# A change to a kernel

A Trainium2 kernel in raw Bass. Each change is traced through the code before it is run; then its result is given, and at the end why.

## The inputs

From the reference program:

~~~python
kernel_name = 'mk_gnn_preln_d4_gnn_r16_2e2a41'
~~~

The reference program's inputs, by name, type and shape:

~~~text
x: float32 [625, 768]
src: int32 [10000]
dst: int32 [10000]
edge_type_3: int32 [10000]
node_type_3: int32 [625]
L0_gnn_W1: float32 [768, 2048]
L0_gnn_a1_src: float32 [4, 512]
L0_gnn_a1_dst: float32 [4, 512]
L0_gnn_b1: float32 [2048]
L0_gnn_W2: float32 [2048, 768]
L0_gnn_a2_src: float32 [1, 768]
L0_gnn_a2_dst: float32 [1, 768]
L0_gnn_b2: float32 [768]
L1_gnn_W1: float32 [768, 2048]
L1_gnn_att_src1: float32 [4, 512]
L1_gnn_att_dst1: float32 [4, 512]
L1_gnn_b1: float32 [2048]
L1_gnn_W2: float32 [2048, 768]
L1_gnn_att_src2: float32 [1, 768]
L1_gnn_att_dst2: float32 [1, 768]
L1_gnn_b2: float32 [768]
L2_gnn_node_emb: float32 [3, 128]
L2_gnn_w_rel1: float32 [3, 896, 896]
L2_gnn_w_root1: float32 [896, 896]
L2_gnn_b1: float32 [896]
L2_gnn_w_rel2: float32 [3, 896, 768]
L2_gnn_w_root2: float32 [896, 768]
L2_gnn_b2: float32 [768]
L2_gnn_w_rel3: float32 [3, 768, 768]
L2_gnn_w_root3: float32 [768, 768]
L2_gnn_b3: float32 [768]
L3_gnn_W1: float32 [768, 768]
L3_gnn_a_src1: float32 [8, 96]
L3_gnn_a_dst1: float32 [8, 96]
L3_gnn_b1: float32 [768]
L3_gnn_W2: float32 [768, 768]
L3_gnn_a_src2: float32 [1, 768]
L3_gnn_a_dst2: float32 [1, 768]
L3_gnn_b2: float32 [768]
~~~

## The kernel

This version passes the check below. Parts that the changes do not touch are left out, as marked.

~~~python
import numpy as np
import concourse.bass as bass
from concourse import mybir
from contextlib import ExitStack
F32, F32R, F16, BF16 = mybir.dt.float32, mybir.dt.float32r, mybir.dt.float16, mybir.dt.bfloat16
U16, I32 = mybir.dt.uint16, mybir.dt.int32
ALU, ACT, AX = mybir.AluOpType, mybir.ActivationFunctionType, mybir.AxisListType
N, D, E, R, TD = 625, 768, 10000, 3, 128
NT = 5
P = N // NT
NP = 628
HC = NP // 2
ET = E // P
EG = 2
NG = ET // EG
SLOTS = 2 * EG
KW = 125
NW = R * N // KW
NB = 16
SP2 = N + 1
BANK = 512
BANKS = 8
STAGED, SPLIT = 3 * 384, 5 * 384
LOADS = 4
WMAX = 384
SLOPE, EPS, ABSENT, FLOOR = 0.2, 1e-5, -1e37, -1e30
PASSES = ((0, 0), (0, 1), (1, 0))
EARLY_K = 4
FIRST_MATRIX = {3: ("project", 3, 0, 384)}
EXACT = 4096.0
CLONES = 2
GAT_HEADS = {0: (4, 512), 1: (4, 512), 3: (8, 96)}
RGCN_IN = {1: 7, 2: 7, 3: 6}
RGCN_CHUNKS = {1: ((0, 384), (384, 256), (640, 256)), 2: ((0, 384), (384, 384)), 3: ((0, 384), (384, 384))}
SCRATCH = 512
class Signals:
    def __init__(self, sems, known):
        self.sems, self.known, self.counts, self.seen = sems, known, dict.fromkeys(sems, 0), {}
    def up(self, name, *key, by=1):
        self.counts[name] += by
        self.seen[key] = (name, self.counts[name])
        return self.sems[name], by
    def same(self, key, *other):
        self.seen[other] = self.seen[key]
    def at(self, *key):
        name, value = self.known.get(key, (next(iter(self.sems)), 1))
        return self.sems[name], value
def groups(w):
    return ((0, 4, 256), (4, 1, 256)) if w <= 256 else ((0, 2, BANK), (2, 2, BANK), (4, 1, BANK))
def tick(l, h, t, lag=3):
    if t == 0:
        yield ("mask_rows", l, h, 0)
    if 0 <= t < NT:
        yield ("score_rows", l, h, t)
    if t + 1 < NT:
        yield ("mask_rows", l, h, t + 1)
    if 1 <= t <= NT:
        yield ("softmax", l, h, t - 1)
    if lag <= t < NT + lag:
        yield ("attention_T", l, h, t - lag)
def rows_of(s):
    yield ("rows", s)
    yield ("rows_lo", s)
    yield ("dots", s)
def wide_heads(l):
    heads = 4
    def chunk(h, i):
        return ("project", l, 2 * h + i, 256)
    def scored(h, d):
        yield ("mask_rows", l, h, d)
        yield ("score_rows", l, h, d)
        if d:
            yield ("softmax", l, h, d - 1)
    if l == 0:
        tiles = [(h, i, k) for h, i in ((0, 0), (0, 1), (1, 0)) for k in range(6)]
        def k_tile():
            h, i, k = tiles.pop(0)
            yield ("part", chunk(h, i), k, k + 1)
            yield ("split", chunk(h, i), k + 1)
            if h == 0 and k == 5:
                yield ("rows", chunk(h, i))
# ... lines 82 to 180 left out
def gat_steps(l):
    heads, dh = GAT_HEADS[l]
    if l == 3:
        yield ("project", l, 0, 384)
        yield from rows_of(("project", l, 0, 384))
        yield ("part", ("project", l, 1, 384), 0, 2)
        yield from (("score_sum", l, 0), ("spread", l, 0), ("scores", l, 0), ("mask_rows", l, 0, 0))
        yield ("project", l, 1, 384)
        yield ("split", ("project", l, 1, 384), 1)
        for t in range(heads * NT + 3):
            h, d = t // NT, t % NT
            if h < heads:
                yield ("score_rows", l, h, d)
                if d == 1 and h + 1 < heads:
                    yield ("score_sum", l, h + 1)
                if d == NT - 1 and h + 1 < heads:
                    yield ("scores", l, h + 1)
            if t + 1 < heads * NT:
                yield ("mask_rows", l, (t + 1) // NT, (t + 1) % NT)
            if h > 1 and d == 2:
                yield ("elu_sum", l, h - 2, 0)
            if 0 < t <= heads * NT:
                yield ("softmax", l, (t - 1) // NT, (t - 1) % NT)
            if h > 1 and d == 2:
                yield ("elu_high", l, h - 2, 0)
            if t == 2:
                yield from rows_of(("project", l, 1, 384))
            if t >= 3:
                yield ("attention_T", l, (t - 3) // NT, (t - 3) % NT)
            if d == 2 and h + 1 < heads:
                yield ("spread", l, h + 1)
            if h and d == 4:
                yield ("aggregate", l, h - 1, 0)
            if h > 1 and d == 0:
                yield ("aggregate_rest", l, h - 2, 0)
            if h > 1 and d == 1:
                yield ("elu", l, h - 2, 0)
        h = heads - 1
        yield from (("aggregate", l, h, 0), ("aggregate_rest", l, h, 0), ("elu", l, h, 0), ("elu_sum", l, h, 0), ("elu_high", l, h, 0))
    else:
        yield from wide_heads(l)
    h = heads
    for c in range(3):
        yield ("project2", l, c, 256)
        yield from rows_of(("project2", l, c, 256))
    yield from (("score_sum", l, h), ("spread", l, h), ("scores", l, h))
    lag = 2 if l == 3 else 3
    for t in range(NT + lag):
        yield from tick(l, h, t, lag)
        if l == 1 and t == 5:
            yield ("split", ("relation", 1, 0, 0, 384), 0)
        if t >= 4:
            yield ("output", l, t - 4)
            if t > 4 and l != 3:
                yield ("norm_T", l + 1, t - 5)
    for d in range(NT + lag - 4, NT):
        yield ("output", l, d)
    if l != 3:
        yield ("norm_T", l + 1, NT - 2)
        yield ("norm_T", l + 1, NT - 1)
def rgcn_steps():
    yield ("embed",)
    for i in (1, 2, 3):
        for c, (f0, w) in enumerate(RGCN_CHUNKS[i]):
            for r in range(R):
                yield ("relation", i, c, r, w)
                yield ("rows", ("relation", i, c, r, w))
                yield ("rows_lo", ("relation", i, c, r, w))
                if i == 1 and c == 0:
                    if r == 0:
                        for k in range(R):
                            yield ("degrees", k)
                    for d in range(NT):
                        yield ("mean_T", r, d)
            if i < 3:
                for f in range(w // 128):
                    yield ("combine", i, c, f)
                    for r in range(R):
                        yield ("relation_sum", i, c, f, r)
            else:
                yield ("combine_rows", c)
                for d in range(NT):
                    yield ("combine_tile", c, d)
                    yield ("row_part", c, d)
                    if c and d:
                        yield ("norm_T", 3, d - 1)
    first = FIRST_MATRIX[3]
    yield ("early", first)
    yield ("norm_T", 3, NT - 1)
    yield ("late", first)
    yield ("split", first, 1)
def steps():
    yield ("split", ("project", 0, 0, 256), 0)
    yield ("touches",)
    for d in range(2):
        yield ("load_x", d)
    yield ("bounds",)
    for d in range(2, NT):
        yield ("load_x", d)
    for d in range(NT):
        yield ("norm_T", 0, d)
    yield from gat_steps(0)
    yield from gat_steps(1)
    yield from rgcn_steps()
    yield ("graph_again",)
    yield from gat_steps(3)
def weight_tiles(I):
    out, begun = {}, dict.fromkeys(FIRST_MATRIX.values(), EARLY_K)
    def begin(s, tiles):
        if s in FIRST_MATRIX.values():
            out["early", s] = tiles[:EARLY_K]
    for l, (heads, dh) in GAT_HEADS.items():
        w1, w2 = I[f"W1_{l}"], I[f"W2_{l}"]
        rows = 128 if l < 3 else 96
        for step in gat_steps(l):
            s, part = (step[1], step[2:]) if step[0] == "part" else (step, None)
            if s[0] == "project":
                c, w = s[2:]
                tiles = [(w1[128 * k:128 * k + 128, c * w:c * w + w], 128, w) for k in range(6)]
            if s[0] == "project2":
                c, w = s[2:]
                tiles = [(w2[rows * k:rows * k + rows, c * w:c * w + w], rows, w)
                         for k in range(heads * dh // rows)]
            if s[0] in ("project", "project2"):
                begin(s, tiles)
                k0, k1 = part or (begun.get(s, 0), len(tiles))
                out[step] = tiles[k0:k1]
                begun[s] = k1
    for s in rgcn_steps():
        if s[0] == "relation":
            _, i, c, r, w = s
            f0 = RGCN_CHUNKS[i][c][0]
            tiles = [(I[f"rel_{i}"][r, 128 * k:128 * k + 128, f0:f0 + w], 128, w) for k in range(RGCN_IN[i])]
            begin(s, tiles)
            out[s] = tiles[begun.get(s, 0):]
        if s[0] == "combine":
            _, i, c, f = s
            f0 = RGCN_CHUNKS[i][c][0] + 128 * f
            out[s] = [(I[f"root_{i}"][128 * k:128 * k + 128, f0:f0 + 128], 128, 128) for k in range(RGCN_IN[i])]
        if s[0] == "combine_rows":
            f0, w = RGCN_CHUNKS[3][s[1]]
            out[s] = [(I["root_3"][128 * k:128 * k + 128, f0:f0 + w], 128, w) for k in range(RGCN_IN[3])]
    return out, begun
def build(nc, I, out, known):
    ctx = ExitStack()
    with ctx:
        STEPS = list(steps())
# ... lines 328 to 338 left out
        def ring(columns):
            wide = next(first_tile[s] for s in STEPS if s[0] == "relation")
            at_col, before = [], []
            for n in range(len(W)):
                size = 256 if n < wide else WMAX
                i = (n if n < wide else n - wide) % (columns // size)
                at_col.append(i * size)
                over = [m for m in range(max(0, n - 16), n)
                        if at_col[m] < i * size + size and i * size < at_col[m] + (256 if m < wide else WMAX)]
                before.append(over[-1] if over else None)
            return at_col, before
        stage_col, stage_before = ring(STAGED)
        pair_col, pair_before = ring(SPLIT)
        def staged(n):
            _, rows, w = W[n]
            return stage[:rows, stage_col[n]:stage_col[n] + w]
        def pair(n, part, w=None):
            _, rows, width = W[n]
            return pairs[:rows, part, pair_col[n]:pair_col[n] + (w or width)]
# ... lines 358 to 387 left out
        sems = {n: ctx.enter_context(nc.semaphore(n)) for n in names + dmas}
        G = Signals(sems, known)
        up, at = G.up, G.at
        base = -(-nc.sbuf_base // 32) * 32
        def sb(name, shape, dt, off):
            off = -(-off // 32) * 32
            return nc.alloc_sbuf_tensor_at(name, shape, dt, offset=base + off)
        tile_b = 2 * NP * 4
        XB = sb("XB", [128, 7, 2, NP], F32R, 0)
        o1 = 7 * tile_b
        XA = sb("XA", [128, 9, 2, NP], F32R, o1)
        og = o1 + 9 * tile_b
        def sg(name, shape, dt, size):
            nonlocal og
            t = sb(name, shape, dt, og)
            og += -(-size // 32) * 32
            return t
        Hg = sg("Hg", [P, NT, 2, 1024], F32R, NT * 2 * 1024 * 4)
        AT = sg("AT", [P, NT, 2, NP], F32R, NT * 2 * NP * 4)
        oprob = og
        prob = sg("prob", [P, NT, NP], F32, NT * NP * 4)
        lnc = sg("lnc", [P, NT, NP], F32, NT * NP * 4)
        asb = sg("asb", [P, 2, NP], F32, 2 * NP * 4)
        ab = sg("ab", [P, 2, 2, WMAX], F32, 4 * WMAX * 4)
        mx = sg("mx", [P, NT], F32, 32)
        den = sg("den", [P, NT], F32, 32)
        rden = sg("rden", [P, NT], F32, 32)
        asp = sg("asp", [P, 2, 8, NT], F32, 2 * 8 * NT * 4)
        asq = sg("asq", [P, 2, NT], F32, 2 * NT * 4)
        ad8 = sg("ad8", [P, 2, NT], F32, 2 * NT * 4)
        asad = sg("asad", [P, 2, 2, NT], F32, 4 * NT * 4)
        b2b = sb("b2b", [P, D], F32, og)
        full = sg("full", [P, NT, 256], F32, NT * 1024)
        ojunk = og
        junk = sg("junk", [P, 2, WMAX], BF16, 4 * WMAX)
        cg_in = sb("cg_in", [P, NT, NP], U16, oprob)
        cw_again = sb("cw_again", [P, 2, NP], F32, oprob + NT * NP * 2)
        ol = o1 + 7 * tile_b
        MT = sb("MT", [128, R, NT, NP], F32R, ol); ol += R * NT * NP * 4
        Hl = sb("Hl", [128, NT, R, 2, WMAX], F32R, ol); ol += NT * R * 2 * WMAX * 4
        cr_in = sb("cr_in", [P, NT, R * N], U16, 0)
        mean = sb("mean", [P, NT, NP], F32, NT * R * N * 2)
        ol = oprob + 3 * tile_b + 2048
        def sl(name, shape, dt, size):
            nonlocal ol
            t = sb(name, shape, dt, ol)
            ol += -(-size // 32) * 32
            return t
        pick = sl("pick", [128, CLONES, NP], F32, CLONES * NP * 4)
        node32 = sl("node32", [128, NP], I32, NP * 4)
        degrees = sl("degrees", [128, R, NP], F32, R * NP * 4)
        scaled = sl("scaled", [128, 2, NP], F32, 2 * NP * 4)
# ... lines 440 to 442 left out
        def sc(name, shape, dt, size):
            nonlocal oc
            t = sb(name, shape, dt, oc)
            oc += -(-size // 32) * 32
            return t
        CW = R * N + 1
# ... lines 449 to 489 left out
        def sa(name, shape, dt, size):
            nonlocal oa
            t = sb(name, shape, dt, oa)
            oa += -(-size // 32) * 32
            return t
        stage = sa("stage", [128, STAGED], F32, STAGED * 4)
# ... lines 496 to 529 left out
        x_scr = nc.dram_tensor("x_scratch", [3, N, D], F32).ap()
        cr_scr = nc.dram_tensor("relation_counts", [N * R, N], U16).ap()
        deg_scr = nc.dram_tensor("relation_degrees", [N * R], F32).ap()
        cn_scr = nc.dram_tensor("edge_counts", [N, NP], U16).ap()
        ps = ctx.enter_context(nc.psum_tensor("ps", [128, BANKS * BANK], F32))
        fill_of, place, user = {}, [], {}
        def slot(q):
            s0 = place[q] * BANK
            return ps[:, s0:min(s0 + 2 * BANK, BANKS * BANK)]
        def halves(q, rows, n=HC):
            return slot(q).rearrange("p (c n) -> p c n", c=2)[:rows, :, :n]
        def pitched(q):
            return slot(q)[:P, :NT * 128].rearrange("p (j c) -> p j c", j=NT)[:, :, :P]
        def h2(ap):
            return ap.rearrange("p (c n) -> p c n", c=2)
        def source(s):
            if s[0] == "project":
                return [(XB, k, 128) for k in range(6)]
            if s[0] == "project2":
                if s[1] == 3:
                    return [(XA, k, 96) for k in range(8)]
                return [(XA, k, 128) if k < 9 else (XB, k - 9, 128) for k in range(16)]
            return [((XB if s[1] == 2 else XA), k, 128) for k in range(RGCN_IN[s[1]])]
        def source_ready(s, k):
            if s[0] == "project":
                return ("input lo", s[1], NT - 1)
            if s[0] == "project2":
                return ("x2 lo", s[1], k) if s[1] == 3 else ("x2 lo", s[1], k // 4, k % 4)
            if s[1] == 1:
                return ("embed lo",) if k == 6 else ("input lo", 2, NT - 1)
            c = next(c for c, (f0, w) in enumerate(RGCN_CHUNKS[s[1] - 1]) if f0 <= 128 * k < f0 + w)
            return ("stage lo", s[1] - 1, c, k - RGCN_CHUNKS[s[1] - 1][c][0] // 128)
        def row_dest(s, s0, n, part, w):
            if s[0] == "project":
                c0 = s[2] * w % 1024
                return Hg[:, s0:s0 + n, part, c0:c0 + w]
            if s[0] == "project2":
                return Hg[:, s0:s0 + n, part, s[2] * w:s[2] * w + w]
            return Hl[:rows_in(s, s0), s0:s0 + n, s[3], part, :w]
        def copied(s):
            return s[0] == "project" and s[-1] == 256
        def psum_rows(q, n, pitch, w, rows=P):
            return slot(q)[:rows, :n * pitch].rearrange("p (n c) -> p n c", n=n)[:, :, :w]
        def rows_in(s, t):
            return P + CLONES if s[0] == "relation" and t == NT - 1 else P
        def att_of(l, h):
            return XB if l == 3 and h % 2 else AT
        gat_projects = [s[1] for s in STEPS if s[0] == "rows" and s[1][0] in ("project", "project2")]
        narrow_projects = [s for s in gat_projects if s[0] == "project" and s[-1] == 256]
        def pieces(s):
            if s[0] == "project" and s[1] == 3:
                return [(4 * s[2] + i, 96 * i, 96) for i in range(4)]
            return [(s[2] if s[0] == "project2" else s[2] % 2, 0, s[3])]
        def last_piece(s):
            _, l, h = s
            heads = GAT_HEADS[l][0]
            if h == heads:
                return ("project2", l, 2, 256)
            return ("project", l, 2 * h + 1, 256) if l < 3 else ("project", l, h // 4, 384)
# ... lines 589 to 603 left out
        def agg_key(l, h, f):
            return (l, h, f) if l < 3 else (l, h)
        def x2_place(l, h, f):
            if l == 3:
                return XA, h
            i = 4 * h + f
            return (XA, i) if i < 9 else (XB, i - 9)
        block = ctx.enter_context(nc.Block())
        @block.tensor
        def _(pe):
# ... lines 614 to 631 left out
            for s in STEPS:
# ... lines 633 to 692 left out
                elif kind in ("attention_T", "mean_T"):
                    M = prob if kind == "attention_T" else mean
# ... lines 695 to 868 left out
                elif kind == "combine_tile":
# ... lines 870 to 876 left out
                        q = acquire("combine_tile", c, d, r, banks=1)
# ... lines 878 to 887 left out
        def _(sp):
            loaded, parted = [0], 0
            def load_weights(upto):
                while loaded[0] < min(upto, len(W)):
                    n = loaded[0]
                    ap = W[n][0]
                    if stage_before[n] is not None:
                        sp.wait_ge(*at("weights lo", stage_before[n]))
                    sp.dma_start(staged(n), ap).then_inc(
                        *up(f"weight_in{n % LOADS}", "weights in", n, by=16))
                    loaded[0] += 1
            sp.dma_start(gdst32[:, :], I["dst"]).then_inc(*up("edges_in", "targets in", by=16))
            sp.dma_start(edge32[:, :, :], I["edges"]).then_inc(*up("edges_in", "edges in", by=16))
            for s in STEPS:
                if s[0] == "count" and s[1] >= 0:
                    w = s[1]
                    sp.wait_ge(*at("relation counts", w))
                    sp.dma_start(cr_scr[KW * w:KW * w + KW, :], cr[:, w % 2, :N]).then_inc(
                        *up(f"counts_out{w % 2}", "counts out", w, by=16))
                    if w % 3 == 2:
                        d = w // 3
                        sp.wait_ge(*at("counts out", w))
                        sp.wait_ge(*at("counts out", w - 1))
                        sp.dma_start(cr_back[:, d, :].rearrange("p (r n) -> p r n", r=R),
                                     cr_scr[R * P * d:R * P * d + R * P, :].rearrange("(p r) n -> p r n", r=R)).then_inc(
# ... lines 913 to 920 left out
                if s[0] == "graph":
                    d = s[1]
                    sp.wait_ge(*at("edge counts", d))
                    sp.dma_start(cn_scr[P * d:P * d + P, :], cn[:, d % 2, :]).then_inc(
                        *up(f"graph_out{d % 2}", "graph out", d, by=16))
                parted = max(parted, split_limit(s))
                load_weights(next((n for n in range(len(W)) if stage_before[n] is not None and stage_before[n] >= parted),
                                  len(W)))
            for d in (NT - 2, NT - 1):
                sp.wait_ge(*at("graph out", d))
            for w in (NW - 2, NW - 1):
                sp.wait_ge(*at("counts out", w))
        @block.gpsimd
        def _(pool):
            split = [0]
            def split_lo(upto):
                while split[0] < min(upto, len(W)):
                    n = split[0]
                    pool.wait_ge(*at("weights hi", n))
                    nc.gpsimd.tensor_tensor(pair(n, 1), staged(n), pair(n, 0).bitcast(F32), ALU.subtract).then_inc(
                        *up("weights_lo", "weights lo", n))
                    split[0] += 1
# ... lines 943 to 954 left out
            def root(n):
# ... lines 956 to 968 left out
                nc.gpsimd.tensor_tensor(nb[:, b, :], nb[:, b, :], rstd[:, b, :], ALU.mult).then_inc(
                    *up("norm_scale", "norm shift", n))
            def log_mask(again, d, whole, b):
                pool.wait_ge(*at("log counts", again, d))
                nc.gpsimd.tensor_tensor(lnc[:, d, :N], lnc[:, d, :N], whole[:, b, :N], ALU.add).then_inc(
                    *up("log_mask", "mask", again, d))
            for s in STEPS:
# ... lines 976 to 985 left out
                    pool.wait_ge(*at("x in", i))
                    nc.gpsimd.tensor_tensor(xl[:, i % 2, :], xl[:, i % 2, :], b2b[:, :], ALU.add).then_inc(
                        *up("x_bias", "x and bias", i))
                elif kind == "graph":
                    d = s[1]
                    pool.wait_ge(*at("edge counts", d))
                    nc.gpsimd.tensor_scalar(lnc[:, d, :N], cn[:, d % 2, :N], 0.0, ABSENT, ALU.is_equal,
                                            ALU.mult).then_inc(*up("pool_step", "absent", False, d))
                    pool.wait_ge(*at("absent", False, d))
                    pool.wait_ge(*at("self loops", d))
                    nc.gpsimd.tensor_scalar(lnc[:, d, P * d:P * d + P], diag[:, d % 2, :], 0.0, ABSENT, ALU.is_equal,
                                            ALU.mult).then_inc(*up("pool_step", "absent self", d))
                    pool.wait_ge(*at("absent self", d))
                    log_mask(False, d, cw, 1 - d % 2)
                elif kind == "graph_again":
                    for d in range(NT):
                        log_mask(True, d, cw_again, d % 2)
                elif kind == "embed":
                    nc.gpsimd.iota(rii[:, :], pattern=[[0, 1]], base=0, channel_multiplier=1).then_inc(
                        *up("pool_step", "relation ids"))
                    nc.gpsimd.iota(node32[:, :], pattern=[[1, NP]], base=0, channel_multiplier=0).then_inc(
                        *up("pool_step", "node ids"))
                if s in norm_of:
                    root(norm_order[norm_of[s]])
        @block.scalar
        def _(act):
            A = nc.scalar.activation
            split = [0]
            def split_hi(upto):
                while split[0] < min(upto, len(W)):
                    n = split[0]
                    act.wait_ge(*at("weights in", n))
                    if pair_before[n] is not None:
                        act.wait_ge(*at("weights used", pair_before[n]))
                    A(pair(n, 0), staged(n), ACT.Copy).then_inc(
                        *up("weights_hi", "weights hi", n))
                    split[0] += 1
# ... lines 1023 to 1039 left out
            def load_vectors(i):
                s = gat_projects[i]
                if i >= 2:
                    act.wait_ge(*at("vectors read", i - 2))
                w = s[3]
                for v, name in enumerate(("a1", "a2")[s[0] == "project2"] + x for x in ("src", "dst")):
                    src = I[f"{name}_{s[1]}"][s[2] * w:s[2] * w + w]
                    act.dma_start(ab[:, i % 2, v, :w], src.partition_broadcast(P)).then_inc(
                        *up(f"att_vec{i % 2}", "vectors in", i, v, by=16))
            def store_x(i, ap, dst):
                act.dma_start(dst, ap).then_inc(*up(f"x_out{i % 2}", "x stored", i, by=16))
            def norm_rows(n, x_ap):
                b = n % 2
                act.wait_ge(*at("norm shift", n))
                l, d = norm_list[n]
                if l:
                    act.wait_ge(*at("filled", "norm_T", *norm_list[n - 1]))
                A(hn[:, :] if l else h_first[:, d], x_ap, ACT.Relu, bias=nb[:, b, :], scale=rstd[:, b, :]).then_inc(
                    *up("norm_rows", "norm rows", *norm_list[n]))
# ... lines 1059 to 1073 left out
            def log_self(d):
                b, wb = d % 2, 1 - d % 2
                act.wait_ge(*at("edge counts", d))
                if d >= 2:
                    act.wait_ge(*at("mask", False, d - 2))
                A(cw[:, wb, :N], cn[:, b, :N], ACT.Ln, bias=tiny[:, :]).then_inc(
                    *up("log_counts", "log edges", d))
                act.wait_ge(*at("self loops", d))
                act.wait_ge(*at("log edges", d))
                A(cw[:, wb, P * d:P * d + P], diag[:, b, :], ACT.Ln, bias=tiny[:, :]).then_inc(
                    *up("log_counts", "log counts", False, d))
            def log_counts(again, d, whole):
                act.wait_ge(*at("at least one", again, d))
                A(whole[:, d % 2, :N], whole[:, d % 2, :N], ACT.Ln).then_inc(
                    *up("log_counts", "log counts", again, d))
            def transposed_hi(s, dest, name):
                d = s[-1]
                act.wait_ge(*at("filled", *s))
                A(dest[:P, 0:NT, 0, P * d:P * d + P], pitched(fill_of[s]), ACT.Copy).then_inc(
                    *up("att_hi", name + " hi", *s[1:]))
            act.dma_start(b1t[:, :16], I["b1_0"]).then_inc(*up("bias_in", "b1 in", 0, by=16))
            for d in range(NT):
                act.dma_start(x_first[:, d], I["x"][P * d:P * d + P, :]).then_inc(
                    *up(f"x_first{d}", "x in", d, by=16))
            for s in STEPS:
# ... lines 1099 to 1106 left out
                elif kind == "count" and s[1] >= 0:
# ... lines 1108 to 1110 left out
                    if w >= 2:
                        act.wait_ge(*at("counts out", w - 2))
                    A(cr[:, w % 2, :].rearrange("p (c n) -> p c n", c=2), halves(q, P, SP2 // 2), ACT.Copy,
                      accum_out=deg[:, w:w + 1]).then_inc(*up("count_rows", "relation counts", w))
                    G.same(("relation counts", w), "free", q)
                elif kind == "graph":
                    log_self(s[1])
                elif kind == "norm_T":
                    l, d = s[1:]
                    X = XA if l == 2 else XB
# ... lines 1121 to 1162 left out
                elif kind == "attention_T":
# ... lines 1164 to 1173 left out
                    if (l, h, d) == (1, 4, NT - 1):
                        act.dma_start(nti[:, :], I["node_type"].partition_broadcast(R)).then_inc(
                            *up("small_in", "types in", by=16))
                        act.dma_start(emf[:, :], I["emb"]).then_inc(*up("small_in", "emb in", by=16))
                elif kind == "mean_T":
                    r, d = s[1:]
# ... lines 1180 to 1217 left out
                elif kind == "output":
                    l, d = s[1:]
                    i = xr[s]
                    if (l, d) == (1, 0):
                        act.wait_ge(*at("filled", "rows", ("project2", 1, 2, 256), 1))
                        act.wait_ge(*at("counts out", NW - 1))
                        act.wait_ge(*at("counts out", NW - 2))
                        act.dma_start(cr_in[:, :, :].rearrange("p t (r n) -> p t r n", r=R),
                                      cr_scr.rearrange("(t p r) n -> p t r n", p=P, r=R)).then_inc(
# ... lines 1227 to 1245 left out
                elif kind == "combine":
# ... lines 1247 to 1255 left out
                    else:
                        act.wait_ge(*at("stage lo", *combine_list[n - 2][1:]))
                    A(h2(rl[:, n % 2, :]), halves(q, 128), ACT.Identity, bias=b1t[:, bcol:bcol + 1]).then_inc(
                        *up("stage_root", "stage root", *s[1:]))
                    G.same(("stage root", *s[1:]), "free", q)
                elif kind == "relation_sum":
                    _, i, c, f, r = s
                    if r == R - 1:
                        act.wait_ge(*at("stage sum", i, c, f))
                        X, xi = (XB if i == 1 else XA), RGCN_CHUNKS[i][c][0] // 128 + f
                        n = combine_order["combine", i, c, f]
                        A(X[:, xi, 0, :], rl[:, n % 2, :], ACT.Relu).then_inc(*up("x2_hi", "stage hi", i, c, f))
                elif kind == "combine_rows":
                    if s[1] == 0:
                        act.wait_ge(*at("stage lo", 2, 1, 2))
                        act.dma_start(b3b[:, :], I["b3_3"].partition_broadcast(P)).then_inc(
                            *up("bias2_in", "b3 in", by=16))
                        load_x(xr["row_part", 0, 0])
                elif kind == "row_part":
                    c, d = s[1:]
                    i = xr[s]
                    if (c, d) != (1, NT - 1):
                        load_x(i + 1)
                    if c == 0:
                        act.wait_ge(*at("x added", i))
                        store_x(i, xo[:, i % 2, :384], x_scr[1, P * d:P * d + P, :384])
                    else:
                        norm_rows(norm_order[(3, d)], xo[:, i % 2, :])
                        store_x(i, xo[:, i % 2, :], x_scr[2, P * d:P * d + P, :])
                elif kind == "graph_again":
                    act.wait_ge(*at("filled", "combine_tile", 1, NT - 1, R - 1))
                    act.wait_ge(*at("graph out", NT - 2))
                    act.wait_ge(*at("graph out", NT - 1))
                    act.dma_start(cg_in[:, :, :], cn_scr.rearrange("(t p) n -> p t n", p=P)).then_inc(
                        *up("graph_in", "graph in", by=16))
                    act.dma_start(b1t[:96, :8], I["b1_3"]).then_inc(*up("bias_in", "b1 in", 3, by=16))
                    load_vectors(len(gat_projects) - 5)
                    for d in range(NT):
                        log_counts(True, d, cw_again)
            for b in range(2):
                act.wait_ge(*at("x stored", len(xr_keys) - 1 - b))
        @block.vector
        def _(dve):
            V = nc.vector
            last_tile = None
            junks, picks_done = [0], [0]
            def stats(n, x_ap):
                b = n % 2
                if n >= 2:
                    dve.wait_ge(*at("norm scale", n - 2))
                for i in range(2):
                    V.bn_stats(bns[:, b, i, :], x_ap[:, 384 * i:384 * i + 384]).then_inc(
                        *up("dve_step", "half stats", n, i))
                dve.wait_ge(*at("half stats", n, 1))
                V.bn_aggr(mv[:, b, :], bns[:, b, :, :].rearrange("p a c -> p (a c)")).then_inc(
                    *up("norm_stats", "norm stats", n))
            bound_steps = iter(range(50))
            def step(instruction):
                key = ("bounds step", next(bound_steps))
                instruction.then_inc(*up("bounds_step", *key))
                dve.wait_ge(*at(*key))
            def minus_hi(out_ap, whole, hi_ap):
                return V.tensor_tensor(out_ap, whole, hi_ap.bitcast(F32), ALU.subtract)
            def finish_tile():
                nonlocal last_tile
                if last_tile is not None:
                    X, xi, m, b, hi, lo = last_tile
                    dve.wait_ge(*at(*hi))
                    if lo[0] == "stage lo":
                        V.scalar_tensor_tensor(out=X[:, xi, 1, :], in0=rl[:, b, :], scalar=0.0,
                                               in1=X[:, xi, 0, :].bitcast(F32), op0=ALU.max,
                                               op1=ALU.subtract).then_inc(*up("x2_lo", *lo))
                    else:
                        minus_hi(X[:m, xi, 1, :], rl[:m, b, :], X[:m, xi, 0, :]).then_inc(*up("x2_lo", *lo))
                last_tile = None
            def transposed_lo(s, dest, name):
                d = s[-1]
                dve.wait_ge(*at(name + " hi", *s[1:]))
                c = slice(P * d, P * d + P)
                minus_hi(dest[:P, 0:NT, 1, c], pitched(fill_of[s]), dest[:P, 0:NT, 0, c]).then_inc(
                    *up("att_lo", name + " lo", *s[1:]))
                G.same((name + " lo", *s[1:]), "free", fill_of[s])
            def sum_relations(d):
                b = d % 2
                dve.wait_ge(*at("counts back", d))
                if d >= 2:
                    dve.wait_ge(*at("graph out", d - 2))
                    dve.wait_ge(*at("mask", False, d - 2))
                T = V.tensor_tensor
                T(cn[:, b, :N], cr_back[:, d, :N], cr_back[:, d, N:2 * N], ALU.add).then_inc(
                    *up("edge_sums", "two relations", d))
                dve.wait_ge(*at("two relations", d))
                T(cn[:, b, :N], cn[:, b, :N], cr_back[:, d, 2 * N:3 * N], ALU.add).then_inc(
                    *up("edge_sums", "edge counts", d))
                dve.wait_ge(*at("edge counts", d))
                dve.wait_ge(*at("ident"))
                T(diag[:, b, :], cn[:, b, P * d:P * d + P], ident[:P, :P], ALU.add).then_inc(
# ... lines 1353 to 1355 left out
            def pick_columns(out_of, rows, n):
                for j in range(CLONES):
                    k = picks_done[0]
                    picks_done[0] += 1
                    if k >= 2:
                        dve.wait_ge(*at("pick", k - 2))
                    V.tensor_tensor_reduce(out=picked[:n, k % 2, :N], in0=rows, in1=pick[:n, j, :N], scale=1.0,
                                           scalar=0.0, op0=ALU.mult, op1=ALU.add, accum_out=out_of(j)).then_inc(
                        *up("stage_step", "pick", k))
                return "pick", picks_done[0] - 1
            def count_columns(r):
                if r == 0:
                    V.memset(MT[:, :, :, N:NP].bitcast(F32), 0.0).then_inc(*up("mean_step", "MT pad"))
                    dve.wait_ge(*at("counts in"))
                for d in range(NT):
                    counts = cr_in[:, d, N * r:N * r + N]
# ... lines 1372 to 1375 left out
                dve.wait_ge(*at(*last))
                V.tensor_scalar(column[:, :, :], column[:, :, :], -EXACT, 0.0, ALU.add, ALU.max).then_inc(
                    *up("mean_step", "beyond", r))
                dve.wait_ge(*at("beyond", r))
                V.tensor_scalar(mean[:, :, N:N + 1], column[:, :, 0:1], EXACT, None, ALU.min).then_inc(
                    *up("mean_step", "first clone", r))
                dve.wait_ge(*at("first clone", r))
                V.scalar_tensor_tensor(out=mean[:, :, N + 1:N + 2], in0=mean[:, :, N:N + 1], scalar=once[:P, :],
                                       in1=column[:, :, 1:2], op0=ALU.mult, op1=ALU.add).then_inc(
                    *up("mean_step", "rows ready", "mean_T", r, 0))
                for d in range(1, NT):
                    G.same(("rows ready", "mean_T", r, 0), "rows ready", "mean_T", r, d)
            def score_pads(again):
                V.memset(asb[:, :, N:NP], 0.0).then_inc(*up("graph", "score pad", again))
                V.memset(lnc[:, :, N:NP], FLOOR).then_inc(*up("graph", "mask pad", again))
                dve.wait_ge(*at("mask pad", again))
            def mask_again():
                score_pads(True)
                for d in range(NT):
                    V.tensor_scalar(lnc[:, d, :N], cg_in[:, d, :N], 0.0, ABSENT, ALU.is_equal, ALU.mult).then_inc(
                        *up("graph", "absent", True, d))
                    if d >= 2:
                        dve.wait_ge(*at("mask", True, d - 2))
                    V.tensor_scalar(cw_again[:, d % 2, :N], cg_in[:, d, :N], 1.0, None, ALU.max).then_inc(
                        *up("graph", "at least one", True, d))
            V.memset(cn[:, :, N:NP], 0).then_inc(*up("graph", "cn pad"))
            V.memset(repeats[:, :, N:NP], 0.0)
            V.memset(tiny[:, :], -1.0 / FLOOR)
            V.memset(ones16[:, :], 1.0).then_inc(*up("repeats", "ones"))
            V.memset(AT[:, :, :, N:NP].bitcast(F32), 0.0).then_inc(*up("graph", "AT pad"))
            score_pads(False)
            for s in STEPS:
                kind = s[0]
                if kind not in ("mask_rows", "score_rows", "softmax", "attention_T", "aggregate", "elu", "elu_high", "combine", "relation_sum", "part",
                                "split", "early", "late", "spread") or (kind == "attention_T" and s[1] < 3):
                    finish_tile()
                if kind == "load_x":
                    i = xr[s]
                    dve.wait_ge(*at("x in", i))
                    stats(s[1], x_first[:, s[1]])
                elif kind == "norm_T":
                    l, d = s[1:]
                    X = XA if l == 2 else XB
# ... lines 1419 to 1536 left out
                    def note(instruction):
                        key = ("repeat", next(n))
                        instruction.then_inc(*up("repeat_step", *key))
                        dve.wait_ge(*at(*key))
# ... lines 1541 to 1709 left out
                elif kind == "embed":
# ... lines 1711 to 1714 left out
                    for j in range(CLONES):
                        V.tensor_scalar(pick[:, j, :], scaled[:, 0, :], pick_id[:, j:j + 1], None,
                                        ALU.is_equal).then_inc(*up("embed", "pick rows", j))
                    dve.wait_ge(*at("emb in"))
                    V.tensor_copy(ntf[:, :], nti[:, :]).then_inc(*up("embed", "types float"))
                    V.memset(nth[:, N:NP].bitcast(F32), 0.0).then_inc(*up("embed", "types pad"))
                    dve.wait_ge(*at("relation ids"))
                    V.tensor_copy(rid[:, :], rii[:, :]).then_inc(*up("embed", "ids float"))
                    V.tensor_copy(emh[:, 0, :], emf[:, :]).then_inc(*up("embed", "emb hi"))
                    dve.wait_ge(*at("emb hi"))
                    minus_hi(emh[:, 1, :], emf[:, :], emh[:, 0, :])
                    V.tensor_scalar(nth[:, :N], ntf[:, :], rid[:, :], None, ALU.is_equal).then_inc(
                        *up("embed", "types"))
                    dve.wait_ge(*at("types"))
# ... lines 1729 to 1739 left out
                elif kind == "relation_sum":
# ... lines 1741 to 1751 left out
                    if r == 0:
                        dve.wait_ge(*at("stage root", i, c, f))
                    else:
                        dve.wait_ge(*at("added", m - 1))
# ... lines 1756 to 1764 left out
                elif kind == "row_part":
# ... lines 1766 to 1782 left out
                    for r in range(R):
                        qr = fill_of["combine_tile", c, d, r]
                        dve.wait_ge(*at("part sum", c, d, r - 1))
                        dve.wait_ge(*at("filled", "combine_tile", c, d, r))
                        V.scalar_tensor_tensor(out=xh, in0=slot(qr)[:P, :384], scalar=inv[:, d, r:r + 1], in1=xh,
                                               op0=ALU.mult, op1=ALU.add).then_inc(
                            *up("dve_step", "part sum", c, d, r))
                        G.same(("part sum", c, d, r), "free", qr)
                    dve.wait_ge(*at("part sum", c, d, R - 1))
                    dve.wait_ge(*at("x in", i))
                    last = V.scalar_tensor_tensor(out=xh, in0=xh, scalar=0.0, in1=xl[:, i % 2, c0:c0 + 384],
                                                  op0=ALU.max, op1=ALU.add)
                    if c:
                        last = V.tensor_copy(xo[:, i % 2, :384], xl[:, i % 2, :384])
                    last.then_inc(*up("x_added", "x added", i))
                    G.same(("x added", i), "x read", i)
                    if c:
                        dve.wait_ge(*at("x added", i))
                        n = norm_order[(3, d)]
                        stats(n, xo[:, i % 2, :])
                elif kind == "graph_again":
                    dve.wait_ge(*at("filled", "combine_tile", 1, NT - 1, R - 1))
                    V.memset(AT[:, :, :, N:NP].bitcast(F32), 0.0).then_inc(*up("graph", "AT pad again"))
                    V.memset(XB[:, 0:6, :, N:NP].bitcast(F32), 0.0).then_inc(*up("graph", "XB pad"))
                    dve.wait_ge(*at("graph in"))
                    mask_again()
    return G.seen
def describe(nc, inputs):
    arrays = {}
    for name, a in inputs.items():
        arrays[name] = nc.dram_tensor(f"in_{name}", a.shape, mybir.dt.from_np(a.dtype), kind="ExternalInput").ap()
    return arrays, nc.dram_tensor("out_x", (N, D), F32, kind="ExternalOutput").ap()
def laid_out(k):
    c = np.ascontiguousarray
    edges = np.stack([k["src"], k["dst"], k["edge_type_3"]]).reshape(3, ET, P)
    out = {"x": c(k["x"]), "edges": c(edges.transpose(2, 0, 1)), "dst": c(k["dst"].reshape(NG, EG * P)),
           "node_type": c(k["node_type_3"]),
           "emb": c(k["L2_gnn_node_emb"])}
    names = {0: ("a1_src", "a1_dst", "a2_src", "a2_dst"), 1: ("att_src1", "att_dst1", "att_src2", "att_dst2"),
             3: ("a_src1", "a_dst1", "a_src2", "a_dst2")}
    for l, (s1, d1, s2, d2) in names.items():
        g = f"L{l}_gnn_"
        rows = 128 if l < 3 else 96
# ... lines 1826 to 1835 left out
def kernel(**inputs):
    import concourse.bacc as bacc
    from concourse.bass_utils import run_bass_kernel_spmd
    arrays = laid_out({n: np.asarray(a) for n, a in inputs.items()})
    known = {}
    for _ in range(2):
        nc = bacc.Bacc("TRN2", target_bir_lowering=False, num_devices=1, dynamic_dma_scratch_size=SCRATCH)
        I, out = describe(nc, arrays)
        known = build(nc, I, out, known)
    r = run_bass_kernel_spmd(nc, [{f"in_{n}": a for n, a in arrays.items()}], core_ids=[0])
    return r.results[0]["out_x"]
~~~

## The check

Each version is built for the chip and then run in the instruction-level simulator with its race detector on. The run must end, and the outputs must be finite and agree with the reference within bounds. A version can fail by a data race, a semaphore race, a deadlock, NaN or inf, wrong values, a read of memory that it has not written, or a refusal by the build. The simulator fills memory that was never written with NaN and refuses most reads of bytes that still belong to an earlier tile.

## Change 1, to the kernel above

~~~diff
--- before.py
+++ after.py
@@ -32,6 +32,7 @@
 GAT_HEADS = {0: (4, 512), 1: (4, 512), 3: (8, 96)}
 RGCN_IN = {1: 7, 2: 7, 3: 6}
 RGCN_CHUNKS = {1: ((0, 384), (384, 256), (640, 256)), 2: ((0, 384), (384, 384)), 3: ((0, 384), (384, 384))}
+AGAIN_AFTER = {(0, 1): (0, 1), (0, 2): (2, 3), (1, 0): (4,)}
 SCRATCH = 512
 class Signals:
     def __init__(self, sems, known):
@@ -246,6 +247,11 @@
                 yield ("relation", i, c, r, w)
                 yield ("rows", ("relation", i, c, r, w))
                 yield ("rows_lo", ("relation", i, c, r, w))
+                if i == 3:
+                    if (c, r) == (0, 0):
+                        yield ("graph_load",)
+                    for d in AGAIN_AFTER.get((c, r), ()):
+                        yield ("graph_again", d)
                 if i == 1 and c == 0:
                     if r == 0:
                         for k in range(R):
@@ -282,7 +288,7 @@
     yield from gat_steps(0)
     yield from gat_steps(1)
     yield from rgcn_steps()
-    yield ("graph_again",)
+    yield ("pads_again",)
     yield from gat_steps(3)
 def weight_tiles(I):
     out, begun = {}, dict.fromkeys(FIRST_MATRIX.values(), EARLY_K)
@@ -407,6 +413,7 @@
         oprob = og
         prob = sg("prob", [P, NT, NP], F32, NT * NP * 4)
         lnc = sg("lnc", [P, NT, NP], F32, NT * NP * 4)
+        oscores = og
         asb = sg("asb", [P, 2, NP], F32, 2 * NP * 4)
         ab = sg("ab", [P, 2, 2, WMAX], F32, 4 * WMAX * 4)
         mx = sg("mx", [P, NT], F32, 32)
@@ -420,8 +427,9 @@
         full = sg("full", [P, NT, 256], F32, NT * 1024)
         ojunk = og
         junk = sg("junk", [P, 2, WMAX], BF16, 4 * WMAX)
-        cg_in = sb("cg_in", [P, NT, NP], U16, oprob)
-        cw_again = sb("cw_again", [P, 2, NP], F32, oprob + NT * NP * 2)
+        cg_four = sb("cg_four", [P, NT - 1, NP], U16, o1 + 6 * tile_b)
+        cg_last = sb("cg_last", [P, NP], U16, 6 * tile_b + 4 * D)
+        cw_again = sb("cw_again", [P, 2, NP], F32, oscores)
         ol = o1 + 7 * tile_b
         MT = sb("MT", [128, R, NT, NP], F32R, ol); ol += R * NT * NP * 4
         Hl = sb("Hl", [128, NT, R, 2, WMAX], F32R, ol); ol += NT * R * 2 * WMAX * 4
@@ -998,8 +1006,8 @@
                     pool.wait_ge(*at("absent self", d))
                     log_mask(False, d, cw, 1 - d % 2)
                 elif kind == "graph_again":
-                    for d in range(NT):
-                        log_mask(True, d, cw_again, d % 2)
+                    d = s[1]
+                    log_mask(True, d, cw_again, d % 2)
                 elif kind == "embed":
                     nc.gpsimd.iota(rii[:, :], pattern=[[0, 1]], base=0, channel_multiplier=1).then_inc(
                         *up("pool_step", "relation ids"))
@@ -1282,16 +1290,19 @@
                     else:
                         norm_rows(norm_order[(3, d)], xo[:, i % 2, :])
                         store_x(i, xo[:, i % 2, :], x_scr[2, P * d:P * d + P, :])
-                elif kind == "graph_again":
-                    act.wait_ge(*at("filled", "combine_tile", 1, NT - 1, R - 1))
+                elif kind == "graph_load":
+                    act.wait_ge(*at("filled", "rows", ("relation", 3, 0, 0, 384), 0))
+                    act.wait_ge(*at("stage lo", 2, 1, 2))
                     act.wait_ge(*at("graph out", NT - 2))
                     act.wait_ge(*at("graph out", NT - 1))
-                    act.dma_start(cg_in[:, :, :], cn_scr.rearrange("(t p) n -> p t n", p=P)).then_inc(
+                    act.dma_start(cg_four[:, :, :], cn_scr[:P * (NT - 1), :].rearrange("(t p) n -> p t n", p=P)).then_inc(
+                        *up("graph_in", "four in", by=16))
+                    act.dma_start(cg_last[:, :], cn_scr[P * (NT - 1):, :]).then_inc(
                         *up("graph_in", "graph in", by=16))
                     act.dma_start(b1t[:96, :8], I["b1_3"]).then_inc(*up("bias_in", "b1 in", 3, by=16))
                     load_vectors(len(gat_projects) - 5)
-                    for d in range(NT):
-                        log_counts(True, d, cw_again)
+                elif kind == "graph_again":
+                    log_counts(True, s[1], cw_again)
             for b in range(2):
                 act.wait_ge(*at("x stored", len(xr_keys) - 1 - b))
         @block.vector
@@ -1389,15 +1400,18 @@
                 V.memset(asb[:, :, N:NP], 0.0).then_inc(*up("graph", "score pad", again))
                 V.memset(lnc[:, :, N:NP], FLOOR).then_inc(*up("graph", "mask pad", again))
                 dve.wait_ge(*at("mask pad", again))
-            def mask_again():
-                score_pads(True)
-                for d in range(NT):
-                    V.tensor_scalar(lnc[:, d, :N], cg_in[:, d, :N], 0.0, ABSENT, ALU.is_equal, ALU.mult).then_inc(
-                        *up("graph", "absent", True, d))
-                    if d >= 2:
-                        dve.wait_ge(*at("mask", True, d - 2))
-                    V.tensor_scalar(cw_again[:, d % 2, :N], cg_in[:, d, :N], 1.0, None, ALU.max).then_inc(
-                        *up("graph", "at least one", True, d))
+            def mask_again(d):
+                if d == 0:
+                    dve.wait_ge(*at("stage lo", 2, 1, 2))
+                    score_pads(True)
+                    dve.wait_ge(*at("graph in"))
+                counts = cg_four[:, d, :N] if d < NT - 1 else cg_last[:, :N]
+                V.tensor_scalar(lnc[:, d, :N], counts, 0.0, ABSENT, ALU.is_equal, ALU.mult).then_inc(
+                    *up("graph", "absent", True, d))
+                if d >= 2:
+                    dve.wait_ge(*at("mask", True, d - 2))
+                V.tensor_scalar(cw_again[:, d % 2, :N], counts, 1.0, None, ALU.max).then_inc(
+                    *up("graph", "at least one", True, d))
             V.memset(cn[:, :, N:NP], 0).then_inc(*up("graph", "cn pad"))
             V.memset(repeats[:, :, N:NP], 0.0)
             V.memset(tiny[:, :], -1.0 / FLOOR)
@@ -1801,11 +1815,11 @@
                         n = norm_order[(3, d)]
                         stats(n, xo[:, i % 2, :])
                 elif kind == "graph_again":
+                    mask_again(s[1])
+                elif kind == "pads_again":
                     dve.wait_ge(*at("filled", "combine_tile", 1, NT - 1, R - 1))
                     V.memset(AT[:, :, :, N:NP].bitcast(F32), 0.0).then_inc(*up("graph", "AT pad again"))
                     V.memset(XB[:, 0:6, :, N:NP].bitcast(F32), 0.0).then_inc(*up("graph", "XB pad"))
-                    dve.wait_ge(*at("graph in"))
-                    mask_again()
     return G.seen
 def describe(nc, inputs):
     arrays = {}
~~~

### Trace

1. Hunks in order.
 - New `AGAIN_AFTER`: (0,1)→d 0,1; (0,2)→d 2,3; (1,0)→d 4.
 - `rgcn_steps` yields `("graph_load",)` after relation (3,0,0) and `("graph_again", d)` after the listed relations.
 - `steps` yields `("pads_again",)` in place of `("graph_again",)`.
 - `oscores` marks the offset of `asb`.
 - `cg_in` becomes `cg_four` (`o1 + 6 * tile_b`) and `cg_last` (`6 * tile_b + 4 * D`); `cw_again` moves onto `oscores`.
 - Pool does one `log_mask` per step.
 - Activation gains `graph_load`: four waits, two count loads on `graph_in`, the `b1t` load and `load_vectors`; `graph_again` does one `log_counts`.
 - Vector's `mask_again(d)` runs per tile, with waits and pads at d = 0.
 - `pads_again` keeps the `AT` and `XB` pads.

2. Trips. The three lists hold d = 0, 1, 2, 3, 4, each once and in order. `i == 3` guards them, so relations 1 and 2 yield none. `graph_load` comes once, before d = 0.

3. Addresses. `tile_b` = 5024, so `o1` = 35168 and Hg starts at 80384. AT starts at 121344 and `oprob` = 146464. `prob` takes 12576, giving `lnc` 159040–171600, `oscores` 171616, `asb` to 176640, and `ab` 176640–182784. In the relation layout MT is 70336–108016 and Hl is 108032–154112. `pick` starts at 146464 + 15072 + 2048 = 163584, `node32` at 168608, `degrees` at 171136 and `scaled` at 178688, ending at 183712. The old `cg_in` at 146464 lay over Hl, whereas the new places lie outside Hl and MT.

4. `cg_four`: is XA tile 6 dead? It holds 4·628·2 = 5024 bytes at 65312–70336, exactly XA tile 6, and ends where MT starts. Relation 1 reads seven XA tiles, tile 6 being the embedding. Relation 2 reads XB. Stage 2 writes XA tiles 0 to 5 (384/128 twice), and relation 3 reads six tiles. The last reader is a stage 1 matmul. Activation waits for `"filled", "rows", ("relation", 3, 0, 0, 384), 0` and `"stage lo", 2, 1, 2`. Both follow that reader: the tensor engine completes matmuls in program order, as the Trainium skill's TensorE page states, and stage lo needs later sums. Layer 3 writes tile 6 again for head 6, long after scores that depend on these masks.

5. `cg_last`: 1256 bytes at 33216–34472, inside XB tile 6 (30144–35168). Relation 2 and its `combine` read seven XB tiles, so tile 6 is live in stage 2. The last `combine` is (2,1,2), whose PSUM result is consumed by `stage root`, then by the sums, then by `stage lo` (2,1,2). That wait therefore covers it. `norm_T` 3 and the pad memset use XB tiles 0 to 5, and `att_of` uses tiles 0 to 4. The offset `4 * D` leaves 3072 bytes in front; `mean`, which ends at 31312, reaches into them, and any other buffer placed there or beside it is in lines left out.

6. The loads. `cn_scr[:500]` rearranged gives [125, 4, 628], and `cn_scr[500:]` gives [125, 628]; both fit. Column pads of `cn` were set to 0 by the `cn pad` memset. Waits on `graph out` 3 and 4, with semaphores split by `d % 2`, cover all five stores.

 The two loads raise `graph_in` by 16 each, and "graph in" records 32. Could 32 be met early? Only these two loads are printed on that semaphore, and 32 needs every increment of both, so both have landed. Nobody waits on "four in" at 16. The partial-count hazard that the Trainium skill's DMA page describes does not arise.

7. `cw_again` over `asb`. Both are [P, 2, NP] F32 from 171616, since `oscores` is taken just before `asb` and is a multiple of 32. `score_pads(True)` writes `asb[:, :, N:NP]`, while `cw_again` writes only `:N`, so the pads survive. `degrees` (171136–178688) lies underneath, and also under the end of `lnc`. It and `pick` serve `relation_sum` and the column picks of stages 1 and 2, whereas the printed `row_part` uses `inv`. Vector waits on `"stage lo", 2, 1, 2` before the first write. That increment is issued by `finish_tile`, reached at the first relation 3 step, so it precedes the wait on the same queue. The uses of `degrees` and `scaled` in left-out lines are not guessed at.

8. `cw_again` slots by hand. d = 0 and 1 fill slots 0 and 1 with no wait. d = 2 waits for `"mask", True, 0`, d = 3 for mask 1, d = 4 for mask 2. Activation's in-place Ln waits for "at least one" d; Pool's add waits for "log counts" d. "absent" d is an earlier Vector increment on the same `graph` semaphore, so the larger value covers the `lnc` write too. `lnc[:, d]` is a separate tile per d.

9. Does layer 3 write `asb` while Pool still reads `cw_again` for d = 3 or 4? The old place had no such overlap. After d = 4 Pool runs the norm work for stage 3, and `norm_rows` waits on `"norm shift", n`. Pool's queue is strict FIFO, and a later instruction completes only when all cores, each past its share of the mask add, have finished. Norm rows feed the transposes, XB, the projection and then the scores, so an `asb` write follows the mask reads.

10. `lnc` written early: it starts at 159040, beyond Hl's end, so late stage 3 matmuls read none of it. The pads get `FLOOR` again at d = 0. Left-out tensors placed by lines 440–489 cannot be checked against it.

11. `ab` and `b1t` loads. `load_vectors(22)` uses slot 0, 176640–179712, over the end of `degrees` and the start of `scaled`. Activation has waited for `stage lo` (2,1,2), after the stage sums that use them. `b1t` is printed as read by `combine`, whose last instruction gave `stage root` (2,1,2), earlier in that chain; stage 3 takes `b3b`.

12. Can the interleaving hang? At d = 0 Vector waits for "graph in", issued by Activation one relation earlier. Activation there needs relation (3,0,0)'s row fill and `stage lo`, both produced in earlier or same-position steps. Within a `graph_again` step the order is Vector, Activation, Pool, and the waits back on masks point to d - 2. Weight splits delayed on Pool feed only later steps; the definitions of `split_limit` and `acquire` are left out. No cycle shows.

13. `pads_again` keeps the wait on the last `combine_tile` before the memset of `AT`, which lies over MT and Hl. The removed wait on Activation had guarded Hl for `cg_in`, which no longer lies there. The operands are SBUF on Vector and Pool, of the same dtypes as before.

14. Weighing: no printed line shows a fault. The riskiest access is `cw_again` on `asb` over `degrees`, closed in front by `dve.wait_ge(*at("stage lo", 2, 1, 2))` and behind by the chain through `norm shift`. The remaining doubt is tensors placed in unseen lines. The forecast is a pass.

Verdict before the run: it passes the check (chance of passing: 80 in 100).

### Result

The version passed the check. It also gave the right result on a Trainium2 chip.

## Why change 1 passed

A near version failed with a data race:

~~~text
RaceCondition: Single-core race (core 0)
WRITE(cw_again_69) without proper synchronization with prior op WRITE(lnc_54) which is DVE instruction #1592, but this WRITE is only synchronized with DVE instructions through #1588.
Prior Instruction I-20919 : DVE TensorScalarPtr out=[dt.float32@lnc_54_set+2512:[[3140, 125], [1, 625]]] in=[dt.uint16@cg_last_68_set:[[628, 125], [1, 625]], 0, -10000000000000000000000000000000000000] op0=AluOpType.is_equal reverse0=False op1=AluOpType.mult reverse1=False apply_transpose=False is_tensor_scalar_addr=False is_scalar_tensor_tensor=False is_tensor_tensor_scan=False negate_second_output=False  update:S[graph]++1
[cut]
~~~

From that version to this one:

~~~diff
--- before.py
+++ after.py
@@ -414,4 +414,5 @@
         prob = sg("prob", [P, NT, NP], F32, NT * NP * 4)
         lnc = sg("lnc", [P, NT, NP], F32, NT * NP * 4)
+        oscores = og
         asb = sg("asb", [P, 2, NP], F32, 2 * NP * 4)
         ab = sg("ab", [P, 2, 2, WMAX], F32, 4 * WMAX * 4)
@@ -429,5 +430,5 @@
         cg_four = sb("cg_four", [P, NT - 1, NP], U16, o1 + 6 * tile_b)
         cg_last = sb("cg_last", [P, NP], U16, 6 * tile_b + 4 * D)
-        cw_again = sb("cw_again", [P, 2, NP], F32, oprob + 2 * NT * NP * 4)
+        cw_again = sb("cw_again", [P, 2, NP], F32, oscores)
         ol = o1 + 7 * tile_b
         MT = sb("MT", [128, R, NT, NP], F32R, ol); ol += R * NT * NP * 4
~~~

It most easily breaks in the placement of `cw_again` beside `lnc`. `oprob` is 146464; `prob` holds 12560 bytes, but `sg` advances by 12576, so `lnc` is 159040–171600 and the next offset is 171616.

The near version's `oprob + 2 * NT * NP * 4` is 171584: two unpadded sizes. It puts `cw_again` on the last 16 bytes of `lnc`, columns 624 to 627 of tile 4. Slot 0 is written for d = 0, 2 and 4. The message names the prior `lnc` write at element 2512 (4·628), `in` `cg_last`, DVE #1592. The later write is only "synchronized with DVE instructions through #1588"; likely Vector's "at least one" at d = 4, which follows "absent" with only a wait on mask 2 between. The printed part of the message does not name the later instruction.

`oscores = og`, taken after `lnc`, starts `cw_again` at 171616, 16 bytes past `lnc`. The two Vector writes at d = 4 then touch different bytes and need no wait. Even if ordered, the near layout would put counts over mask column 624 and the `FLOOR` pads (not run).

The rule behind the message: overlapping writes on the Vector engine need proper synchronization, a wait that covers the earlier write or an explicit drain. The VectorE page agrees that queue order alone does not make a same-engine read-after-write safe; the overlap follows from the code's padding.

The trace in hindsight. Step 3 decided it: its `lnc` end, 171600, and `oscores`, 171616, recount correctly and leave 16 clear bytes. Step 7 never tests that gap; it treats `asb` and `degrees`, and step 14 ranks `degrees` as the main risk, so the near fault's border was computed but not named. One clause is false: step 13 says that `AT` lies over MT and Hl, but `AT` is 121344–146464 and MT ends at 108016, so it lies over Hl alone; the forecast does not rest on it.

Steps 5, 7 and 10 rest partly on left-out lines: the neighbours of `cg_last`, the users of `degrees` and `scaled`, and tensors near `lnc`. Step 7's statement that `pick` serves stages 1 and 2 leans on unseen lines. `lnc` covers `pick` and `node32` too, which step 10 does not discuss. Step 9 relies on `asb` writers not printed. The simulator pass settles these doubts for the checker; on the chip only a right result was reported.

To carry over. When a buffer is moved to an address beside a padded allocation, add up the start and end in bytes including the 32-byte rounding. Where the ranges overlap, check that two writes on one Vector queue have between them a wait that covers the first write, or an explicit drain.
